# A change to a kernel

A Trainium2 kernel in raw Bass. Each change is traced through the code before it is run; then its result is given, and at the end why.

## The inputs

The reference program's inputs, by name, type and shape:

~~~text
x: float32 [128, 64, 128]
adj: float32 [64, 64]
L0_gnn_W1: float32 [128, 128]
L0_gnn_b1: float32 [128]
L0_gnn_W2: float32 [128, 128]
L0_gnn_b2: float32 [128]
L0_ffn_Wg: float32 [128, 8]
L0_ffn_bg: float32 [8]
L0_ffn_W1: float32 [8, 128, 512]
L0_ffn_b1: float32 [8, 512]
L0_ffn_W2: float32 [8, 512, 128]
L0_ffn_b2: float32 [8, 128]
L1_gnn_Wg0: float32 [128, 128]
L1_gnn_bg0: float32 [128]
L1_gnn_Wg1: float32 [128, 128]
L1_gnn_bg1: float32 [128]
L1_gnn_Wih: float32 [4, 512, 128]
L1_gnn_Whh: float32 [4, 512, 128]
L1_gnn_bih: float32 [4, 512]
L1_gnn_bhh: float32 [4, 512]
L1_ffn_W1: float32 [128, 512]
L1_ffn_b1: float32 [512]
L1_ffn_Wg: float32 [512, 8]
L1_ffn_bg: float32 [8]
L1_ffn_Wd: float32 [8, 512, 128]
L1_ffn_bd: float32 [8, 128]
~~~

## The kernel

This version passes the check below. Parts that the changes do not touch are left out, as marked.

~~~python
from contextlib import ExitStack
import concourse.bass as bass
from concourse import mybir
F32 = mybir.dt.float32
I32 = mybir.dt.int32
BF16 = mybir.dt.bfloat16
ALU = mybir.AluOpType
ACT = mybir.ActivationFunctionType
AX = mybir.AxisListType
ds = bass.ds
P = 128
N = 64
D = 128
B = 128
TILES = B * N // P
GT = 4
GROUPS = TILES // GT
GC = GT * P
HID = 512
C = HID // P
E = 8
EPS = 1e-5
SKIPS = 4
# ... lines 24 to 30 stand in the diff
BIAS_ROWS = SKIPS * GATES + E * C + C + 1
STEPS = N - 2
HALF = N // 2
# ... lines 34 to 40 left out
AHEAD = 8
TINY = 1e-30
NUDGE = 1e-15
HUGE = 1e12
STRETCH = 4.0
# ... lines 46 to 51 stand in the diff
    def __init__(self, eng, sem):
        self.eng, self.sem, self.n = eng, sem, 0
# ... lines 54 to 57 left out
    def put(self, ins):
        ins.then_inc(self.sem, 1)
        self.n += 1
        return self.n
    def need(self, n):
        if n:
            self.eng.wait_ge(self.sem, n)
    def reset(self):
        if self.n:
            self.eng.wait_ge(self.sem, self.n)
            self.eng.sem_inc(self.sem, -self.n)
        self.n = 0
def sweep(eng, step, last=GROUPS):
# ... lines 71 to 83 left out
        def sb(name, shape, dtype=F32):
            return own.enter_context(nc.sbuf_tensor("h_" + name, shape, dtype))
        def col(name, rows=P):
            return sb(name, [rows, 1])[:, :]
        pivot, minus = sb("pivot", [P, P]), sb("minus", [P, N])
        M = sb("M", [N, P])
# ... lines 90 to 92 left out
        half_B, root = sb("half_B", [P, N]), sb("root", [P, N])
        deg, scale, offd = sb("deg", [P, N]), sb("scale", [P, N]), sb("offd", [N, N])
# ... lines 95 to 105 left out
        both, upper_half, lower_half = (sb(n, [P, P], BF16) for n in ("both", "upper_half", "lower_half"))
        swap, below = sb("swap", [P, P]), sb("below", [P, P])
        diag2, coup2, need = sb("diag2", [P, HALF]), sb("coup2", [P, HALF]), sb("need", [P, N])
# ... lines 109 to 119 left out
        rows, rows2 = sb("rows", [BIAS_ROWS, P]), sb("rows2", [SKIPS * GATES, P])
        ps, ident, ones, BDU, BDUT, BDAT = k.ps, k.ident, k.ones, k.BDU, k.BDUT, k.BDAT
# ... lines 122 to 131 left out
        ch, s_load = k.ch, k.s_load
        block = own.enter_context(nc.Block())
# ... lines 134 to 191 left out
            def normalized(g, tiles):
                if g >= 2:
                    pool.wait_ge(s_tokens, g - 1)
                for j in range(tiles):
                    n = g * GT + j
                    last = pool.tensor_scalar(k.ZB[g % 2][:, j * P:(j + 1) * P], k.X[:, n, :], k.mean[:, n:n + 1],
                                              k.rstd[:, n:n + 1], ALU.subtract, ALU.mult)
                last.then_inc(s_z, 1)
# ... lines 200 to 289 left out
            def normalized(g):
                if g >= 2:
                    act.wait_ge(s_tokens, g - 1)
                for j in range(GT // 2, GT):
                    n = g * GT + j
                    last = act.activation(k.ZB[g % 2][:, j * P:(j + 1) * P], k.X[:, n, :], ACT.Identity,
                                          bias=k.vb[:, n:n + 1], scale=k.rstd[:, n:n + 1])
                last.then_inc(s_za, 1)
# ... lines 298 to 662 left out
        last = dve.bn_stats(k.st6[:, ds(g * GT + j, 1), :].rearrange("p a s -> p (a s)"),
                            k.X[:, ds(g * GT + j, 1), :].rearrange("p a d -> p (a d)"))
    last.then_inc(s_stats, 1)
def norm_scale(dve, k, link, s_std, s_std_done):
    me, ve, mo, vo = k.st6[:, :, 1], k.st6[:, :, 2], k.st6[:, :, 4], k.st6[:, :, 5]
# ... lines 668 to 671 left out
    link(dve.scalar_tensor_tensor(out=k.va[:, :], in0=k.va[:, :], scalar=0.25, in1=k.vb[:, :],
                                  op0=ALU.mult, op1=ALU.add))
# ... lines 674 to 687 left out
        last = dve.tensor_scalar(k.ZB[u][:, j * P:(j + 1) * P],
                                 k.X[:, ds(g * GT + j, 1), :].rearrange("p a d -> p (a d)"),
                                 k.mean[:, ds(g * GT + j, 1)], k.rstd[:, ds(g * GT + j, 1)],
                                 ALU.subtract, ALU.mult)
# ... lines 692 to 699 left out
    s_stats, mixed, h_ready, dn_done, o_ready, back_done, added = (
        sem("a_" + n) for n in "stats mixed h dn o back added".split())
# ... lines 702 to 705 left out
        block = own.enter_context(nc.Block())
# ... lines 707 to 726 left out
        def _(act):
            for g in range(GROUPS):
                u = g % 2
                act.wait_ge(mixed, g + 1)
                if g >= 2:
                    act.wait_ge(dn_done, g - 1)
                act.activation(HT[u][:, :], MIX[u][:, :], ACT.Relu, bias=k.b_g0up[:, :]).then_inc(h_ready, 1)
# ... lines 734 to 759 left out
    link(dve.tensor_reduce(out=m, in_=scores, axis=AX.X, op=ALU.max))
# ... lines 761 to 763 left out
    link(dve.tensor_reduce(out=top, in_=t, axis=AX.X, op=ALU.max))
    link(dve.tensor_tensor(out, t, top[:, :, None].to_broadcast([P, tiles, E]), ALU.is_equal))
def rows_of_tiles(dram):
    return dram.rearrange("(t p) d -> p t d", p=P)
# ... lines 768 to 779 left out
    z_ready, turned, turned_sb, logits, logits_sb, s_ex, s_exd = (
        sem("b_z"), sem("b_turned"), sem("b_turned_sb"), sem("b_logits"), sem("b_logits_sb"),
        sem("b_ex"), sem("b_exd"))
    kept = [sem(f"b_kept{u}") for u in range(2)]
    TR, GA = [k.ps[0], k.ps[1]], [k.ps[2], k.ps[3]]
# ... lines 785 to 789 left out
        block = own.enter_context(nc.Block())
        @block.sync
        def _(sp):
            keep_normalized(sp, k, z, z_ready, kept)
# ... lines 794 to 859 left out
def gate1(nc, k, sem, z):
    s_std, s_std_done, z_ready, turned, turned_sb, up, gelu, scores, scores_sb, logits, logits_sb, s_ex, s_exd = (
        sem(f"j_{n}") for n in "std std_done z turned turned_sb up gelu scores scores_sb logits logits_sb ex exd".split())
    kept = [sem(f"j_kept{u}") for u in range(2)]
    TR, UP, SC, GA = k.ps[0:2], k.ps[2:6], k.ps[6], k.ps[7]
    with ExitStack() as own:
        H = [own.enter_context(nc.sbuf_tensor(f"j_H{u}", [P, C, GC], F32)) for u in range(2)]
# ... lines 867 to 870 left out
        block = own.enter_context(nc.Block())
        @block.sync
        def _(sp):
            keep_normalized(sp, k, z, z_ready, kept)
# ... lines 875 to 961 left out
def route(nc, k, sem, tag, choices, slots, block):
    marks, counted, oh_ready, ab_ready, oh_used, listed, placed = (
        sem(f"{tag}_{n}") for n in "marks counted oh ab used listed placed".split())
    n = len(choices)
    cols_, tiles = slots // P, slots // block
    most = B * N // block
    RANK, TOT, LIST, SEATS = k.ps[0], k.ps[1], k.ps[2], k.ps[3]
    s_kept = sem(f"{tag}_kept")
    DEEP = 4
    with ExitStack() as own:
        def mine(name, shape, dtype=F32):
            return own.enter_context(nc.sbuf_tensor(f"{tag}_{name}", shape, dtype))
        M, tot, S, slot, prod = (mine(x, [P, E, TILES]) for x in ("M", "tot", "S", "slot", "prod"))
        ones = mine("ones", [P, E * TILES])
        cnt, nb, end, off = (mine(x, [P, E]) for x in ("cnt", "nb", "end", "off"))
        fill, steps = mine("fill", [P, E, most]), mine("steps", [P, most])
        te, ef = mine("te", [1, tiles, E]), mine("ef", [1, tiles])
        pos = mine("pos", [P, TILES])
        part = mine("part", [P, TILES], I32)
        before_lo = [mine(f"before_lo{c}", [P, TILES]) for c in range(n)]
        hi = [mine(f"hi{c}", [P, TILES]) for c in range(n)]
        above = [mine(f"above{b}", [P, P]) for b in range(DEEP)]
        summed = mine("summed", [P, cols_])
        ohh = [mine(f"ohh{b}", [P, cols_]) for b in range(DEEP)]
        zero = mine("zero", [P, cols_])
        program = own.enter_context(nc.Block())
# ... lines 988 to 990 left out
            def by_expert(buf):
                return buf[:, :, :].rearrange("p t e -> p e t")
# ... lines 993 to 1048 left out
        def _(act):
            act.wait_ge(placed, 1)
            with act.Fori(0, TILES * n // DEEP) as i:
                for b in range(DEEP):
                    t, c = i * (DEEP // n) + b // n, b % n
                    act.wait_ge(oh_used, i * DEEP + (b + 1))
                    act.activation(above[b][:, :], k.irow[:, 0:P], ACT.Sign,
                                   bias=before_lo[c][:, ds(t, 1)]).then_inc(ab_ready, 1)
        @program.tensor
        def _(pe):
            pe.wait_ge(marks, 1)
            pe.matmul(RANK[:, :], k.upper[:, :], M[:, :, :].rearrange("p e t -> p (e t)"), start=True, stop=True)
            pe.matmul(TOT[:, :], k.ones[:, :], M[:, :, :].rearrange("p e t -> p (e t)"),
                      start=True, stop=True).then_inc(counted, 1)
            pe.matmul(LIST[:, 0:cols_], k.ident[:, :], zero[:, :], start=True, stop=False)
            with pe.Fori(0, TILES * n // DEEP) as i:
                for b in range(DEEP):
                    pe.wait_ge(oh_ready, i * DEEP + (b + 1))
                    pe.wait_ge(ab_ready, i * DEEP + (b + 1))
                    pe.matmul(LIST[:, 0:cols_], above[b][:, :], ohh[b][:, :], start=False, stop=False).then_inc(oh_used, 1)
# ... lines 1069 to 1074 stand in the diff
    fetched, stored = ([sem(f"{tag}_{n}{u}") for u in range(2)] for n in ("fetched", "stored"))
    TR, UP, Y = k.ps[0:2], [k.ps[2:4], k.ps[4:6]], k.ps[6:8]
    NT, HALVES = slots // SLOT_TILE, SLOT_TILE // P
    yt = rows_of_tiles(y)
    with ExitStack() as own:
        def mine(name, shape, dtype=F32):
            return [own.enter_context(nc.sbuf_tensor(f"{tag}_{name}{u}", shape, dtype)) for u in range(2)]
        idx = [mine(f"idx{h}_", [P, 1], I32) for h in range(HALVES)]
        Z, ZT, ys = mine("Z", [P, HALVES, P]), mine("ZT", [P, SLOT_TILE]), mine("ys", [P, HALVES, D])
        H = mine("H", [P, C, SLOT_TILE])
        w1, b1 = mine("w1", [P, HID]), mine("b1", [P, C])
        block = own.enter_context(nc.Block())
# ... lines 1087 to 1136 left out
            def turn_out(t, u):
                act.wait_ge(turned, t + 1)
                act.activation(ZT[u][:, :], TR[u][:, 0:SLOT_TILE], ACT.Copy).then_inc(turned_sb, 1)
# ... lines 1140 to 1155 left out
        def _(pe):
            def turn(t, u, r):
                pe.wait_ge(fetched[u], (r + 1) * (16 * HALVES))
                if not (isinstance(t, int) and t < 2):
                    pe.wait_ge(turned_sb, t - 1)
                for h in range(HALVES):
                    last = pe.transpose(TR[u][:, h * P:(h + 1) * P], Z[u][:, h, :], k.ident[:, :])
                last.then_inc(turned, 1)
            def step(t, u, r):
# ... lines 1165 to 1180 left out
                if not first:
# ... lines 1182 to 1192 left out
                    last.then_inc(dn, 1)
            sweep(pe, step, NT)
        @block.sync
        def _(sp):
            def step(t, u, r):
                if isinstance(t, int) and t == NT:
                    return
                sp.wait_ge(y_ready, t + 1)
                sp.dma_start(yt[:, ds(t * HALVES, HALVES), :], ys[u][:, :, :]).then_inc(stored[u], 16)
# ... lines 1202 to 1207 stand in the diff
        if n >= FETCHES:
            pool.wait_ge(used, n + 1 - FETCHES)
        for f in range(2):
            t, c = tile_of(n, f)
            pool.indirect_dma_start(Y[b][f][:, :], None, y,
                                    bass.IndirectOffsetOnAxis(ap=k.seat[c][:, t:t + 1], axis=0)
                                    ).then_inc(fetched[b], 16)
def combine1(nc, k, sem, y, out_tok):
    used, s_out = (sem(f"v_{n}") for n in "used out".split())
    fetched = [sem(f"v_fetched{b}") for b in range(FETCHES)]
    STEPS_ = TILES // 2
    with ExitStack() as own:
        Y = [[own.enter_context(nc.sbuf_tensor(f"v_Y{u}{f}", [P, D], F32)) for f in range(2)] for u in range(FETCHES)]
        block = own.enter_context(nc.Block())
        @block.gpsimd
        def _(pool):
            fetch_rows(pool, k, y, Y, fetched, used, lambda s, f: (s * 2 + f, 0), STEPS_)
        @block.vector
        def _(dve):
            with dve.Fori(0, STEPS_ // FETCHES) as i:
                for b in range(FETCHES):
                    dve.wait_ge(fetched[b], i * 32 + 32)
                    for f in range(2):
                        t = i * (2 * FETCHES) + (2 * b + f)
                        xt = k.X[:, ds(t, 1), :].rearrange("p a d -> p (a d)")
                        last = dve.scalar_tensor_tensor(out=xt, in0=Y[b][f][:, :], scalar=k.W1[:, ds(t, 1)],
                                                        in1=xt, op0=ALU.mult, op1=ALU.add)
                    last.then_inc(used, 1)
        @block.sync
        def _(sp):
            with sp.Fori(0, STEPS_) as s:
                sp.wait_ge(used, s + 1)
                sp.dma_start(out_tok[:, ds(s * 2, 2), :], k.X[:, ds(s * 2, 2), :]).then_inc(s_out, 16)
            sp.wait_ge(s_out, 16 * STEPS_)
def inverse_root(dve, link, k, v, out, bits, half, t):
    link(dve.tensor_scalar(bits.bitcast(I32), v.bitcast(I32), 1, None, ALU.logical_shift_right))
    link.put(dve.tensor_scalar(half, v, -0.5, None, ALU.mult))
    link(dve.tensor_scalar(out.bitcast(I32), bits.bitcast(I32), -1.0, SEED, ALU.mult, ALU.add))
    for _ in range(3):
        link(dve.tensor_tensor(t, out, half, ALU.mult))
        link(dve.tensor_tensor(t, t, out, ALU.mult))
        link(dve.scalar_tensor_tensor(out=out, in0=t, scalar=1.5, in1=out, op0=ALU.add, op1=ALU.mult))
def gnn1(nc, k, sem, y):
# ... lines 1251 to 1256 stand in the diff
    with ExitStack() as own:
        def pair(name):
            return [own.enter_context(nc.sbuf_tensor(f"d_{name}{u}", [P, GC], F32)) for u in range(2)]
# ... lines 1260 to 1273 stand in the diff
                                            ).then_inc(fetched[b], 16)
        @block.vector
# ... lines 1276 to 1307 stand in the diff
                if g >= 2:
                    dve.wait_ge(mix2, g - 1)
                tt_(O[u][:, :].rearrange("p (t d) -> p t d", d=D), DN[:, :].rearrange("p (t d) -> p t d", d=D),
# ... lines 1311 to 1391 stand in the diff
                        c = slice(j * P, (j + 1) * P)
                        last = pe.matmul(MIX[u][:, c], k.ZB[u][:, c], k.BDAT[:, :], start=True, stop=True)
                    last.then_inc(mixed, 1)
# ... lines 1395 to 1402 left out
                if g < GROUPS:
# ... lines 1404 to 1406 left out
                    pe.matmul(UP[:, :], k.w_g1[:, 0, :], k.ZS[u][:, :], start=True, stop=False)
                    pe.matmul(UP[:, :], k.b_g1a[:, :], k.adjsum[:, :], start=False, stop=True).then_inc(up, 1)
# ... lines 1409 to 1418 stand in the diff
                        pe.wait_ge(o_ready, g)
                    for j in range(GT):
                        c = slice(j * P, (j + 1) * P)
                        last = pe.matmul(DN[:, c], HT[u][:, c], k.w_g1[:, 1, :], start=True, stop=True)
                    last.then_inc(dn, 1)
# ... lines 1424 to 1427 left out
def lstm(nc, k, sem):
    fed, gated, cell, tanh_c, hid = sem("e_fed"), sem("e_gated"), sem("e_cell"), sem("e_tanhc"), sem("e_hid")
# ... lines 1430 to 1432 left out
        gi, gf, gg, go, cs, tcs, hs = (own_sb(n) for n in ("gi", "gf", "gg", "go", "cs", "tc", "hs"))
        tmp = own_sb("tmp")
        gates = [gi, gf, gg, go]
        block = own.enter_context(nc.Block())
# ... lines 1437 to 1519 left out
    copied, turned, added, s_stats = sem("f_copied"), sem("f_turned"), sem("f_added"), sem("f_stats")
    with nc.Block() as block:
        @block.scalar
        def _(act):
            def step(g, u, r):
                if isinstance(g, int) and g == GROUPS:
                    return
                if not (isinstance(g, int) and g < 2):
                    act.wait_ge(turned, g - 1)
                act.activation(k.ZS[u][:, :].rearrange("h (b t) -> h b t", t=N),
                               sequences(k.BIG, g).rearrange("h t b -> h b t"), ACT.Copy).then_inc(copied, 1)
            sweep(act, step)
# ... lines 1532 to 1559 left out
def gnn_ffn_kernel(nc, x, adj, g0_W1, g0_b1, g0_W2, g0_b2, f0_Wg, f0_bg, f0_W1, f0_b1, f0_W2, f0_b2,
# ... lines 1561 to 1563 left out
    with ExitStack() as ctx:
        def sb(name, shape, dtype=F32):
            return ctx.enter_context(nc.sbuf_tensor(name, shape, dtype))
        def sem(name):
            return ctx.enter_context(nc.semaphore(name))
        ps = [ctx.enter_context(nc.psum_tensor(f"ps{i}", [P, GC], F32)) for i in range(8)]
        X = sb("X", [P, TILES, D])
        BIG = sb("BIG", [P, B * N])
        k = Shared()
        k.ps, k.X, k.BIG = ps, X, BIG
# ... lines 1574 to 1580 stand in the diff
        k.w_dn1 = sb("w_dn1", [P, E, C, D])
        k.w_ihT = sb("w_ihT", [P, SKIPS * GATES, P])
        k.w_hhT = sb("w_hhT", [P, SKIPS * GATES, P])
        k.bias_cols = sb("bias_cols", [P, BIAS_ROWS])
        k.b_lstm = k.bias_cols[:, 0:SKIPS * GATES]
        k.b_up0 = k.bias_cols[:, SKIPS * GATES:SKIPS * GATES + E * C]
# ... lines 1587 to 1593 left out
        k.b_dn0 = sb("b_dn0", [P, E, D])
        k.b_dn1 = sb("b_dn1", [P, E, D])
        k.ident = sb("ident", [P, P])
        k.ones = sb("ones", [P, P])
# ... lines 1598 to 1601 left out
        k.ga, k.gb, k.gm, k.gs = (sb(n, [P, GT]) for n in ("ga", "gb", "gm", "gs"))
        k.irow = sb("irow", [P, IROW])
        k.token = sb("token", [P, TILES])
        k.upper = sb("upper", [P, P])
        k.jump = sb("jump", [P, P])
        k.prio = sb("prio", [P, E])
        k.LG = sb("LG", [P, TILES, E])
        k.K1, k.K2 = sb("K1", [P, TILES, E]), sb("K2", [P, TILES, E])
# ... lines 1610 to 1616 stand in the diff
        k.ZS = [sb(f"ZS{u}", [P, GC]) for u in range(2)]
        A = sb("A", [N, P])
# ... lines 1619 to 1628 stand in the diff
                (k.b_gate1[:, :], everywhere(f1_bg))]
        rest += [(k.w_dn0[:, e, :, :], f0_W2[e].rearrange("(c p) d -> p c d", p=P)) for e in range(E)]
        rest += [(k.w_dn1[:, e, :, :], f1_Wd[e].rearrange("(c p) d -> p c d", p=P)) for e in range(E)]
        rest += [(buf[:, :, :].rearrange("p e d -> p (e d)"), everywhere(b.rearrange("e d -> (e d)")))
                 for buf, b in ((k.b_dn0, f0_b2), (k.b_dn1, f1_bd))]
# ... lines 1634 to 1643 left out
        early = []
        def early_sem(name):
            early.append(nc.alloc_semaphore(name=name))
            return early[-1]
        spectrum(nc, k, early_sem, A, {"adj": adj, "rows": rows_of, "raw": raw_of, "rest": rest}, x_tok)
        nc.clear_and_free_semaphores(early)
        nc.all_engine_barrier()
        z0, z1 = (nc.dram_tensor(f"z{u}", (B * N, D), F32, kind="Internal").ap() for u in range(2))
        y0 = nc.dram_tensor("y0", (SLOTS0, D), F32, kind="Internal").ap()
# ... lines 1653 to 1660 stand in the diff
        gate1(nc, k, sem, z1)
        route(nc, k, sem, "t", [k.K1], SLOTS1, P)
        experts(nc, k, sem, "g", z1, y1, SLOTS1, k.w_up1, None, k.w_dn1, k.b_up1, k.b_dn1)
# ... lines 1664 to 1669 left out
def kernel(**inputs):
# ... lines 1671 to 1676 left out
    for name in _INS:
        a = _np.ascontiguousarray(inputs[name])
        arrays[f"in_{name}_dram"] = a
        args.append(nc.dram_tensor(f"in_{name}_dram", a.shape, _mybir.dt.from_np(a.dtype), kind="ExternalInput").ap())
    for i, (shape, dtype) in enumerate(_OUTS):
        dt = _mybir.dt.from_np(_np.dtype(dtype))
        args.append(nc.dram_tensor(f"out_{i}_dram", shape, dt, kind="ExternalOutput").ap())
# ... lines 1684 to 1686 left out
~~~

## The check

Each version is built for the chip and then run in the instruction-level simulator with its race detector on. The run must end, and the outputs must be finite and agree with the reference within bounds. A version can fail by a data race, a semaphore race, a deadlock, NaN or inf, wrong values, a read of memory that it has not written, or a refusal by the build. The simulator fills memory that was never written with NaN and refuses most reads of bytes that still belong to an earlier tile. The race detector takes semaphore waits and drains, with what follows from them, as order. Queue order serves between TensorE's matmuls and transposes, except in the row-tile case below; on another engine it does not order a compute instruction's write after an earlier compute instruction's read, whatever the distance. It also counts as data races, when nothing orders them, two engines on one PSUM bank and 32-partition quadrant, reads included; two matmuls from different row tiles of one tiling mode into one bank and quadrant; and two Pool instructions in which different Q7 cores both read or both write the same 16 partitions, the cores being counted from each operand's start partition. A wait on an engine's compute instruction covers its earlier compute instructions. Most reads of SBUF or PSUM bytes last written under another tensor's name are refused, padding included.

## Change 1, to the kernel above

~~~diff
--- before.py
+++ after.py
@@ -24,7 +24,10 @@
 GATES = 4
 FETCHES = GT
 SLOT_TILE = 2 * P
-SLOTS0 = (2 * B * N + E * (SLOT_TILE - 1)) // SLOT_TILE * SLOT_TILE
+SHARES = 2
+SHARE = TILES // SHARES
+REGION = -(-((2 * SHARE * P + E * (P - 1)) // P * P) // SLOT_TILE) * SLOT_TILE // P
+SLOTS0 = SHARES * REGION * P
 SLOTS1 = -(-((B * N + E * (P - 1)) // P * P) // SLOT_TILE) * SLOT_TILE
 CONSTS = 11 + E
 IROW = max(SLOTS0 // P, P)
@@ -46,6 +49,10 @@
 NOW = STEPS // 2
 EARLY = (PASSES - 1) * (len(LEAVES) - 2)
 AT_ROOT = GROUPS - 1
+Z_RING, Z_SEMS = 64, 8
+Z_FIRST = 112
+Y_RING = 6
+LAG = 40
 class Shared:
     pass
 class Chain:
@@ -1069,6 +1076,129 @@
             pe.matmul(LIST[:, 0:cols_], k.ident[:, :], zero[:, :], start=False, stop=True).then_inc(listed, 1)
             pe.wait_ge(s_kept, 1)
             pe.matmul(SEATS[:, 0:cols_], k.jump[:, :], summed[:, :], start=True, stop=True).then_inc(listed, 1)
+def route_shares(nc, k, sem):
+    marks, counted, oh_ready, ab_ready, oh_used, listed, placed = (
+        sem(f"r_{n}") for n in "marks counted oh ab used listed placed".split())
+    choices = [k.K1, k.K2]
+    n = len(choices)
+    cols_ = SLOTS0 // P
+    most = SHARE
+    S_E = SHARES * E
+    RANK, TOT, LIST, SEATS = k.ps[0], k.ps[1], k.ps[2], k.ps[3]
+    s_kept = sem("r_kept")
+    DEEP = 4
+    TURNS = SHARE * n // DEEP
+    with ExitStack() as own:
+        def mine(name, shape, dtype=F32):
+            return own.enter_context(nc.sbuf_tensor(f"r_{name}", shape, dtype))
+        M, tot, S, slot, prod = (mine(x, [P, S_E, SHARE]) for x in ("M", "tot", "S", "slot", "prod"))
+        ones = mine("ones", [P, E * TILES])
+        cnt, nb, end, off = (mine(x, [P, S_E]) for x in ("cnt", "nb", "end", "off"))
+        fill, steps = mine("fill", [P, S_E, most]), mine("steps", [P, most])
+        te, ef = mine("te", [1, cols_, E]), mine("ef", [1, cols_])
+        pos = mine("pos", [P, TILES])
+        part = mine("part", [P, TILES], I32)
+        before_lo = [mine(f"before_lo{c}", [P, TILES]) for c in range(n)]
+        hi = [mine(f"hi{c}", [P, TILES]) for c in range(n)]
+        above = [mine(f"above{b}", [P, P]) for b in range(DEEP)]
+        summed = mine("summed", [P, cols_])
+        ohh = [mine(f"ohh{b}", [P, REGION]) for b in range(DEEP)]
+        zero = mine("zero", [P, cols_])
+        program = own.enter_context(nc.Block())
+        @program.vector
+        def _(dve):
+            link = Chain(dve, k.ch)
+            def by_expert(buf):
+                return buf[:, :, :].rearrange("p (h t) e -> p h e t", t=SHARE)
+            def by_share(buf):
+                return buf[:, :, :].rearrange("p (h e) t -> p h e t", e=E)
+            link(dve.memset(zero[:, :], 0.0))
+            for h in range(SHARES):
+                last = dve.tensor_tensor(by_share(M)[:, h], by_expert(choices[0])[:, h], by_expert(choices[1])[:, h], ALU.add)
+            last.then_inc(marks, 1)
+            link(dve.memset(ones[:, :], 1.0))
+            link(dve.tensor_scalar(steps[:, :], k.irow[:, 0:most], float(P), None, ALU.mult))
+            dve.wait_ge(counted, 1)
+            flat = "p e t -> p (e t)"
+            link(dve.tensor_copy(tot[:, :, :].rearrange(flat), TOT[:, :]))
+            link(dve.tensor_tensor_scan(S[:, :, :].rearrange(flat), ones[:, :], tot[:, :, :].rearrange(flat), 0.0,
+                                        ALU.mult, ALU.add))
+            link(dve.tensor_copy(cnt[:, 0:1], S[:, 0, SHARE - 1:SHARE]))
+            link(dve.tensor_tensor(cnt[:, 1:S_E], S[:, 1:S_E, SHARE - 1], S[:, 0:S_E - 1, SHARE - 1], ALU.subtract))
+            link(dve.tensor_tensor(fill[:, :, :], cnt[:, :, None].to_broadcast([P, S_E, most]),
+                                   steps[:, None, :].to_broadcast([P, S_E, most]), ALU.is_gt))
+            link(dve.tensor_reduce(out=nb[:, :], in_=fill[:, :, :], axis=AX.X, op=ALU.add))
+            for h in range(SHARES):
+                of = slice(h * E, (h + 1) * E)
+                link(dve.tensor_tensor_scan(end[:, of], ones[:, 0:E], nb[:, of], float(h * REGION), ALU.mult, ALU.add))
+            link(dve.tensor_tensor(off[:, :], end[:, :], nb[:, :], ALU.subtract))
+            link(dve.scalar_tensor_tensor(out=off[:, :], in0=off[:, :], scalar=float(P), in1=cnt[:, :],
+                                          op0=ALU.mult, op1=ALU.add))
+            link(dve.tensor_tensor(off[:, :], off[:, :], S[:, :, SHARE - 1], ALU.subtract))
+            link(dve.tensor_tensor(S[:, :, :], S[:, :, :], tot[:, :, :], ALU.subtract))
+            link(dve.tensor_tensor(slot[:, :, :], S[:, :, :], RANK[:, :].rearrange("p (e t) -> p e t", t=SHARE),
+                                   ALU.add))
+            link(dve.tensor_tensor(slot[:, :, :], slot[:, :, :], off[:, :, None].to_broadcast([P, S_E, SHARE]), ALU.add))
+            for c in range(n):
+                for h in range(SHARES):
+                    link(dve.tensor_tensor(by_share(prod)[:, h], by_share(slot)[:, h], by_expert(choices[c])[:, h], ALU.mult))
+                link(dve.tensor_reduce(out=pos[:, :].rearrange("p (h t) -> p h t", t=SHARE),
+                                       in_=by_share(prod).rearrange("p h e t -> p h t e"), axis=AX.X, op=ALU.add))
+                link(dve.tensor_copy(k.seat[c][:, :], pos[:, :]))
+                link(dve.tensor_scalar(part[:, :], k.seat[c][:, :], P - 1, None, ALU.bitwise_and))
+                link(dve.tensor_scalar(before_lo[c][:, :], part[:, :], -1.0, 0.5, ALU.mult, ALU.add))
+                link(dve.tensor_scalar(part[:, :], k.seat[c][:, :], P.bit_length() - 1, None,
+                                       ALU.logical_shift_right))
+                link(dve.tensor_copy(hi[c][:, :], part[:, :]))
+            for h in range(SHARES):
+                of = slice(h * REGION, (h + 1) * REGION)
+                link(dve.tensor_tensor(te[:, of, :], k.irow[0:1, of, None].to_broadcast([1, REGION, E]),
+                                       end[0:1, None, h * E:(h + 1) * E].to_broadcast([1, REGION, E]), ALU.is_ge))
+            link(dve.tensor_reduce(out=ef[:, :], in_=te[:, :, :], axis=AX.X, op=ALU.add))
+            link(dve.tensor_scalar(ef[:, :], ef[:, :], float(E - 1), None, ALU.min))
+            link(dve.tensor_copy(k.expert[:, :], ef[:, :]))
+            link.reset()
+            dve.sem_inc(placed, 1)
+            dve.sem_inc(oh_used, DEEP)
+            for h in range(SHARES):
+                with dve.Fori(0, TURNS) as i:
+                    for b in range(DEEP):
+                        t, c = i * (DEEP // n) + (h * SHARE + b // n), b % n
+                        dve.wait_ge(oh_used, i * DEEP + (h * TURNS * DEEP + b + 1))
+                        dve.tensor_scalar(ohh[b][:, :], k.irow[:, h * REGION:(h + 1) * REGION], hi[c][:, ds(t, 1)],
+                                          k.token[:, ds(t, 1)], ALU.is_equal, ALU.mult).then_inc(oh_ready, 1)
+            dve.wait_ge(listed, 1)
+            dve.tensor_copy(summed[:, :], LIST[:, 0:cols_]).then_inc(s_kept, 1)
+            dve.wait_ge(listed, 2)
+            link(dve.tensor_copy(k.sitter[:, 0:cols_], SEATS[:, 0:cols_]))
+            link.reset()
+        @program.scalar
+        def _(act):
+            act.wait_ge(placed, 1)
+            for h in range(SHARES):
+                with act.Fori(0, TURNS) as i:
+                    for b in range(DEEP):
+                        t, c = i * (DEEP // n) + (h * SHARE + b // n), b % n
+                        act.wait_ge(oh_used, i * DEEP + (h * TURNS * DEEP + b + 1))
+                        act.activation(above[b][:, :], k.irow[:, 0:P], ACT.Sign,
+                                       bias=before_lo[c][:, ds(t, 1)]).then_inc(ab_ready, 1)
+        @program.tensor
+        def _(pe):
+            pe.wait_ge(marks, 1)
+            pe.matmul(RANK[:, :], k.upper[:, :], M[:, :, :].rearrange("p e t -> p (e t)"), start=True, stop=True)
+            pe.matmul(TOT[:, :], k.ones[:, :], M[:, :, :].rearrange("p e t -> p (e t)"),
+                      start=True, stop=True).then_inc(counted, 1)
+            pe.matmul(LIST[:, 0:cols_], k.ident[:, :], zero[:, :], start=True, stop=False)
+            for h in range(SHARES):
+                with pe.Fori(0, TURNS) as i:
+                    for b in range(DEEP):
+                        pe.wait_ge(oh_ready, i * DEEP + (h * TURNS * DEEP + b + 1))
+                        pe.wait_ge(ab_ready, i * DEEP + (h * TURNS * DEEP + b + 1))
+                        pe.matmul(LIST[:, h * REGION:(h + 1) * REGION], above[b][:, :], ohh[b][:, :],
+                                  start=False, stop=False).then_inc(oh_used, 1)
+            pe.matmul(LIST[:, 0:cols_], k.ident[:, :], zero[:, :], start=False, stop=True).then_inc(listed, 1)
+            pe.wait_ge(s_kept, 1)
+            pe.matmul(SEATS[:, 0:cols_], k.jump[:, :], summed[:, :], start=True, stop=True).then_inc(listed, 1)
 def experts(nc, k, sem, tag, z, y, slots, w_up_all, w_up, w_dn, b_up, b_dn):
     w_ready, turned, turned_sb, up, gelu, dn, y_ready, copied = (
         sem(f"{tag}_{n}") for n in "w turned turned_sb up gelu dn y copied".split())
@@ -1202,6 +1332,187 @@
             sweep(sp, step, NT)
             sp.wait_ge(stored[0], 16 * ((NT + 1) // 2))
             sp.wait_ge(stored[1], 16 * (NT // 2))
+def scale_of(dve, link, k, r, bits, half, root):
+    tt_, ts_, stt = dve.tensor_tensor, dve.tensor_scalar, dve.scalar_tensor_tensor
+    a, b, m = k.va[:, r], k.vb[:, r], k.mean[:, r]
+    me, ve, mo, vo = (k.st6[:, r, n] for n in (1, 2, 4, 5))
+    link.need(link.n)
+    got_even = link.put(tt_(a, me, mo, ALU.subtract))
+    got_both = link.put(tt_(b, ve, vo, ALU.add))
+    link.put(tt_(m, me, mo, ALU.add))
+    link.need(got_both)
+    got_sum = link.put(ts_(b, b, 1.0 / D, EPS, ALU.mult, ALU.add))
+    link.need(got_even)
+    link(tt_(a, a, a, ALU.mult))
+    link.need(got_sum)
+    link(stt(out=a, in0=a, scalar=0.25, in1=b, op0=ALU.mult, op1=ALU.add))
+    inverse_root(dve, link, k, a, k.rstd[:, r], bits, half, root)
+    return stt(out=k.mean[:, r], in0=m, scalar=-0.5, in1=k.rstd[:, r], op0=ALU.mult, op1=ALU.mult)
+def combined(dve, link, k, n, rows):
+    link(dve.scalar_tensor_tensor(out=k.X[:, n, :], in0=rows[0][:, :], scalar=k.W1[:, n:n + 1], in1=k.X[:, n, :],
+                                  op0=ALU.mult, op1=ALU.add))
+    return dve.scalar_tensor_tensor(out=k.X[:, n, :], in0=rows[1][:, :], scalar=k.W2[:, n:n + 1], in1=k.X[:, n, :],
+                                    op0=ALU.mult, op1=ALU.add)
+def experts_in(nc, k, sem, z, y, w_up):
+    b_ready, turned, turned_sb, up, gelu, dn, y_ready, used = (
+        sem("c_" + n) for n in "b turned turned_sb up gelu dn y used".split())
+    z_in = [sem(f"c_z{b}") for b in range(Z_SEMS)]
+    y_in = [sem(f"c_y{b}") for b in range(Y_RING)]
+    w_in = [sem(f"c_w{b}") for b in range(3)]
+    stored = [sem(f"c_stored{u}") for u in range(2)]
+    TR, UP, Y = k.ps[0:2], [k.ps[2:4], k.ps[4:6]], k.ps[6:8]
+    HALVES = SLOT_TILE // P
+    NT, PER = SLOTS0 // SLOT_TILE, C * HALVES
+    FIRST = NT // SHARES
+    yt = rows_of_tiles(y)
+    with ExitStack() as own:
+        def mine(name, shape, count=2):
+            return [own.enter_context(nc.sbuf_tensor(f"c_{name}{u}", shape, F32)) for u in range(count)]
+        ZT, ys, H = mine("ZT", [P, SLOT_TILE]), mine("ys", [P, HALVES, D]), mine("H", [P, C, SLOT_TILE])
+        w1 = [mine(f"w1_{b}_", [P, HID]) for b in range(3)]
+        b1 = [mine(f"b1_{b}_", [P, C]) for b in range(2)]
+        rows = [mine(f"rows{b}_", [P, D]) for b in range(Y_RING)]
+        block = own.enter_context(nc.Block())
+        def seats(n):
+            return k.BIG[:, n % Z_RING * P:(n % Z_RING + 1) * P]
+        @block.gpsimd
+        def _(pool):
+            def fetch(n):
+                if n >= Z_RING:
+                    pool.wait_ge(turned, (n - Z_RING) // HALVES + 1)
+                if n >= Z_SEMS:
+                    pool.wait_ge(z_in[n % Z_SEMS], 16 * (n // Z_SEMS))
+                pool.indirect_dma_start(seats(n), None, z, bass.IndirectOffsetOnAxis(ap=k.sitter[:, n:n + 1], axis=0)
+                                        ).then_inc(z_in[n % Z_SEMS], 16)
+            for n in range(Z_FIRST):
+                fetch(n)
+            for u in range(2):
+                pool.wait_ge(stored[u], 16 * (FIRST // 2))
+            for m in range(SHARE):
+                if m >= Y_RING:
+                    pool.wait_ge(used, m + 1 - Y_RING)
+                for c in range(2):
+                    pool.indirect_dma_start(rows[m % Y_RING][c][:, :], None, y,
+                                            bass.IndirectOffsetOnAxis(ap=k.seat[c][:, m:m + 1], axis=0)
+                                            ).then_inc(y_in[m % Y_RING], 16)
+                if Z_FIRST + m < NT * HALVES:
+                    fetch(Z_FIRST + m)
+        @block.sync
+        def _(sp):
+            def weights(t):
+                if t >= 3:
+                    sp.wait_ge(up, (t - 2) * PER)
+                for h in range(HALVES):
+                    e = sp.value_load(k.expert[0:1, t * HALVES + h:t * HALVES + h + 1], min_val=0, max_val=E - 1)
+                    sp.dma_start(w1[t % 3][h][:, :], w_up[ds(e, 1), :, :].rearrange("a d h -> (a d) h")).then_inc(w_in[t % 3], 16)
+            def store(t):
+                sp.wait_ge(y_ready, t + 1)
+                sp.dma_start(yt[:, t * HALVES:(t + 1) * HALVES, :], ys[t % 2][:, :, :]).then_inc(stored[t % 2], 16)
+            weights(0)
+            weights(1)
+            for t in range(NT):
+                if t + 2 < NT:
+                    weights(t + 2)
+                if t >= 1:
+                    store(t - 1)
+            store(NT - 1)
+            for u in range(2):
+                sp.wait_ge(stored[u], 16 * (NT // 2))
+        @block.vector
+        def _(dve):
+            link = Chain(dve, k.ch)
+            b2 = k.b_dn0[:, :, :].rearrange("p e d -> p (e d)")
+            es = {}
+            def biases(t):
+                es[t] = [dve.value_load(k.expert[0:1, t * HALVES + h:t * HALVES + h + 1], min_val=0, max_val=E - 1)
+                         for h in range(HALVES)]
+                if t >= 2:
+                    dve.wait_ge(gelu, (t - 1) * PER)
+                for h in range(HALVES):
+                    last = dve.tensor_copy(b1[t % 2][h][:, :], k.b_up0[:, ds(es[t][h] * C, C)])
+                last.then_inc(b_ready, 1)
+            def bias_out(t):
+                dve.wait_ge(dn, t + 1)
+                if t >= 2:
+                    dve.wait_ge(stored[t % 2], 16 * (t // 2))
+                for h in range(HALVES):
+                    last = dve.tensor_tensor(ys[t % 2][:, h, :], Y[t % 2][:, h * D:(h + 1) * D],
+                                             b2[:, ds(es[t][h] * D, D)], ALU.add)
+                last.then_inc(y_ready, 1)
+            def combine(m):
+                dve.wait_ge(y_in[m % Y_RING], 32 * (m // Y_RING + 1))
+                combined(dve, link, k, m, rows[m % Y_RING]).then_inc(used, 1)
+            def stats(m):
+                dve.wait_ge(used, m + 1)
+                link.put(dve.bn_stats(k.st6[:, m, :], k.X[:, m, :]))
+            biases(0)
+            for t in range(NT + 1):
+                if t + 1 < NT:
+                    biases(t + 1)
+                if t >= 1:
+                    bias_out(t - 1)
+                if 0 <= t - LAG < SHARE:
+                    combine(t - LAG)
+                if 0 <= t - LAG - 1 < SHARE:
+                    stats(t - LAG - 1)
+            link.reset()
+        @block.scalar
+        def _(act):
+            def turn_out(t):
+                act.wait_ge(turned, t + 1)
+                act.activation(ZT[t % 2][:, :], TR[t % 2][:, 0:SLOT_TILE], ACT.Copy).then_inc(turned_sb, 1)
+            turn_out(0)
+            for t in range(NT):
+                u = t % 2
+                act.wait_ge(b_ready, t + 1)
+                if t >= 2:
+                    act.wait_ge(dn, t - 1)
+                for c in range(C):
+                    for h in range(HALVES):
+                        act.wait_ge(up, t * PER + (c * HALVES + h + 1))
+                        act.activation(H[u][:, c, h * P:(h + 1) * P],
+                                       UP[u][c // 2][:, c % 2 * SLOT_TILE + h * P:c % 2 * SLOT_TILE + (h + 1) * P],
+                                       ACT.Gelu, bias=b1[u][h][:, c:c + 1]).then_inc(gelu, 1)
+                if t + 1 < NT:
+                    turn_out(t + 1)
+        @block.tensor
+        def _(pe):
+            w2 = k.w_dn0[:, :, :, :].rearrange("p e c d -> p (e c d)")
+            def turn(t):
+                for h in range(HALVES):
+                    n = t * HALVES + h
+                    pe.wait_ge(z_in[n % Z_SEMS], 16 * (n // Z_SEMS + 1))
+                if t >= 2:
+                    pe.wait_ge(turned_sb, t - 1)
+                for h in range(HALVES):
+                    last = pe.transpose(TR[t % 2][:, h * P:(h + 1) * P], seats(t * HALVES + h), k.ident[:, :])
+                last.then_inc(turned, 1)
+            turn(0)
+            for t in range(NT + 1):
+                u = t % 2
+                if t < NT:
+                    pe.wait_ge(turned_sb, t + 1)
+                    pe.wait_ge(w_in[t % 3], 16 * HALVES * (t // 3 + 1))
+                    if t >= 2:
+                        pe.wait_ge(gelu, (t - 1) * PER)
+                    for c in range(C):
+                        for h in range(HALVES):
+                            pe.matmul(UP[u][c // 2][:, c % 2 * SLOT_TILE + h * P:c % 2 * SLOT_TILE + (h + 1) * P],
+                                      w1[t % 3][h][:, c * P:(c + 1) * P], ZT[u][:, h * P:(h + 1) * P],
+                                      start=True, stop=True).then_inc(up, 1)
+                if t + 1 < NT:
+                    turn(t + 1)
+                if t >= 1:
+                    es = [pe.value_load(k.expert[0:1, (t - 1) * HALVES + h:(t - 1) * HALVES + h + 1], min_val=0, max_val=E - 1)
+                          for h in range(HALVES)]
+                    pe.wait_ge(gelu, t * PER)
+                    if t >= 3:
+                        pe.wait_ge(y_ready, t - 2)
+                    for h in range(HALVES):
+                        for c in range(C):
+                            last = pe.matmul(Y[1 - u][:, h * D:(h + 1) * D], H[1 - u][:, c, h * P:(h + 1) * P],
+                                             w2[:, ds(es[h] * (C * D) + c * D, D)], start=(c == 0), stop=(c == C - 1))
+                    last.then_inc(dn, 1)
 def fetch_rows(pool, k, y, Y, fetched, used, tile_of, turns):
     for n in range(turns):
         b = n % FETCHES
@@ -1251,6 +1562,7 @@
     (scaled, z_ready, mixed, mixed_sb, up, h_ready, dn, o_ready, mix2, h2, used, fed, gated, cell, tanh_c, hid) = (
         sem("d_" + n) for n in
         "scaled z mixed mixed_sb up h dn o mix2 h2 used fed gated cell tanhc hid".split())
+    early = GROUPS // SHARES
     fetched = [sem(f"d_fetched{b}") for b in range(AHEAD)]
     MIX, UP, DN, MIX2, GATE = [k.ps[0], k.ps[7]], k.ps[1], k.ps[2], k.ps[3], k.ps[4:7]
     USED = [0, 2, 3]
@@ -1260,14 +1572,14 @@
         Y = [[own.enter_context(nc.sbuf_tensor(f"d_Y{b}{f}", [P, D], F32)) for f in range(2)] for b in range(AHEAD)]
         O, HT, HS, gi, gg, go, cs, tcs = (pair(n) for n in "O H HS gi gg go cs tc".split())
         gates = {0: gi, 2: gg, 3: go}
-        bits, half, root = (own.enter_context(nc.sbuf_tensor(f"d_{n}", [P, GT], F32)) for n in ("bits", "half", "root"))
+        bits, half, root = (own.enter_context(nc.sbuf_tensor(f"d_{n}", [P, SHARE], F32)) for n in ("bits", "half", "root"))
         block = own.enter_context(nc.Block())
         @block.gpsimd
         def _(pool):
-            for n in range(TILES):
-                b = n % AHEAD
-                if n >= AHEAD:
-                    pool.wait_ge(used, n + 1 - AHEAD)
+            for m in range(TILES - SHARE):
+                b, n = m % AHEAD, SHARE + m
+                if m >= AHEAD:
+                    pool.wait_ge(used, m + 1 - AHEAD)
                 for f in range(2):
                     pool.indirect_dma_start(Y[b][f][:, :], None, y,
                                             bass.IndirectOffsetOnAxis(ap=k.seat[f][:, n:n + 1], axis=0)
@@ -1276,32 +1588,16 @@
         def _(dve):
             link = Chain(dve, k.ch)
             tt_, ts_, stt = dve.tensor_tensor, dve.tensor_scalar, dve.scalar_tensor_tensor
-            def combine(n):
-                b = n % AHEAD
-                dve.wait_ge(fetched[b], 32 * (n // AHEAD + 1))
-                link(stt(out=k.X[:, n, :], in0=Y[b][0][:, :], scalar=k.W1[:, n:n + 1], in1=k.X[:, n, :],
-                         op0=ALU.mult, op1=ALU.add))
-                stt(out=k.X[:, n, :], in0=Y[b][1][:, :], scalar=k.W2[:, n:n + 1], in1=k.X[:, n, :],
-                    op0=ALU.mult, op1=ALU.add).then_inc(used, 1)
-            def stats(n):
-                dve.wait_ge(used, n + 1)
-                link.put(dve.bn_stats(k.st6[:, n, :], k.X[:, n, :]))
-            def scale(g):
-                r = slice(g * GT, (g + 1) * GT)
-                me, ve, mo, vo = (k.st6[:, r, n] for n in (1, 2, 4, 5))
-                link.need(link.n)
-                got_even = link.put(tt_(k.ga[:, :], me, mo, ALU.subtract))
-                got_both = link.put(tt_(k.gb[:, :], ve, vo, ALU.add))
-                link.put(tt_(k.gm[:, :], me, mo, ALU.add))
-                link.need(got_both)
-                got_sum = link.put(ts_(k.gb[:, :], k.gb[:, :], 1.0 / D, EPS, ALU.mult, ALU.add))
-                link.need(got_even)
-                link(tt_(k.ga[:, :], k.ga[:, :], k.ga[:, :], ALU.mult))
-                link.need(got_sum)
-                link(stt(out=k.ga[:, :], in0=k.ga[:, :], scalar=0.25, in1=k.gb[:, :], op0=ALU.mult, op1=ALU.add))
-                inverse_root(dve, link, k, k.ga[:, :], k.rstd[:, r], bits[:, :], half[:, :], root[:, :])
-                stt(out=k.mean[:, r], in0=k.gm[:, :], scalar=-0.5, in1=k.rstd[:, r],
-                    op0=ALU.mult, op1=ALU.mult).then_inc(scaled, 1)
+            def combine(m):
+                b = m % AHEAD
+                dve.wait_ge(fetched[b], 32 * (m // AHEAD + 1))
+                combined(dve, link, k, SHARE + m, Y[b]).then_inc(used, 1)
+            def stats(m):
+                dve.wait_ge(used, m + 1)
+                link.put(dve.bn_stats(k.st6[:, SHARE + m, :], k.X[:, SHARE + m, :]))
+            def scale(first, groups):
+                t, w = first * GT, groups * GT
+                scale_of(dve, link, k, slice(t, t + w), bits[:, 0:w], half[:, 0:w], root[:, 0:w]).then_inc(scaled, groups)
             def add_bias(g):
                 u = g % 2
                 dve.wait_ge(dn, g + 1)
@@ -1311,81 +1607,97 @@
                     k.b_g1b[:, None, :].to_broadcast([P, GT, D]), ALU.add).then_inc(o_ready, 1)
             def new_cell(g):
                 u = g % 2
-                dve.wait_ge(gated, g + 1)
+                dve.wait_ge(gated, g * 3 + 2)
                 if g >= 2:
                     dve.wait_ge(tanh_c, g - 1)
                 tt_(cs[u][:, :], gi[u][:, :], gg[u][:, :], ALU.mult).then_inc(cell, 1)
             def new_state(g):
                 u = g % 2
+                dve.wait_ge(gated, g * 3 + 3)
                 dve.wait_ge(tanh_c, g + 1)
                 tt_(sequences(k.BIG, g).rearrange("h t b -> h b t"), go[u][:, :].rearrange("h (b t) -> h b t", t=N),
                     tcs[u][:, :].rearrange("h (b t) -> h b t", t=N), ALU.mult).then_inc(hid, 1)
+            scale(0, early)
+            done, scaled_to = 0, early
             for g in range(GROUPS + 3):
-                for j in range(GT):
-                    if g < GROUPS:
-                        combine(g * GT + j)
-                        stats(g * GT + j)
+                for j in range(3):
+                    if g >= 2 and done < TILES - SHARE:
+                        combine(done)
+                        stats(done)
+                        done += 1
                     if j == 0 and g >= 3:
                         new_state(g - 3)
-                if g < GROUPS:
-                    scale(g)
                 if 1 <= g <= GROUPS:
                     add_bias(g - 1)
+                if scaled_to < GROUPS and done >= (scaled_to + 2 - early) * GT:
+                    scale(scaled_to, 2)
+                    scaled_to += 2
                 if 2 <= g <= GROUPS + 1:
                     new_cell(g - 2)
             link.reset()
             dve.wait_ge(hid, GROUPS)
         @block.scalar
         def _(act):
-            def normalized(g):
+            def normalized(g, tiles):
                 u = g % 2
-                act.wait_ge(scaled, g + 1)
-                if g >= 2:
-                    act.wait_ge(mixed, g - 1)
-                for j in range(GT):
+                for j in tiles:
                     n = g * GT + j
                     last = act.activation(k.ZB[u][:, j * P:(j + 1) * P], k.X[:, n, :], ACT.Identity,
                                           bias=k.mean[:, n:n + 1], scale=k.rstd[:, n:n + 1])
                 last.then_inc(z_ready, 1)
-            def gate(g):
-                u = g % 2
-                act.wait_ge(fed, g + 1)
+            def gate(g, n):
+                act.wait_ge(fed, g * 3 + n + 1)
+                j = USED[n]
+                act.activation(gates[j][g % 2][:, :], GATE[n][:, :], ACT.Tanh if j == 2 else ACT.Sigmoid,
+                               bias=k.b_lstm[:, j:j + 1]).then_inc(gated, 1)
+            def new_tanh(g):
+                act.wait_ge(cell, g + 1)
                 if g >= 2:
                     act.wait_ge(hid, g - 1)
-                for n, j in enumerate(USED):
-                    last = act.activation(gates[j][u][:, :], GATE[n][:, :], ACT.Tanh if j == 2 else ACT.Sigmoid,
-                                          bias=k.b_lstm[:, j:j + 1])
-                last.then_inc(gated, 1)
-            normalized(0)
-            for g in range(GROUPS + 1):
+                act.activation(tcs[g % 2][:, :], cs[g % 2][:, :], ACT.Tanh).then_inc(tanh_c, 1)
+            act.wait_ge(scaled, 2)
+            normalized(0, range(GT))
+            normalized(1, range(GT))
+            for g in range(GROUPS + 2):
                 u = g % 2
                 if g < GROUPS:
                     act.wait_ge(mixed, g + 1)
                     if g >= 2:
                         act.wait_ge(up, g - 1)
                     act.activation(k.ZS[u][:, :], MIX[u][:, :], ACT.Copy).then_inc(mixed_sb, 1)
-                if g >= 1:
+                if 1 <= g <= GROUPS:
                     act.wait_ge(mix2, g)
                     if g >= 3:
-                        act.wait_ge(fed, g - 2)
+                        act.wait_ge(fed, (g - 2) * 3)
                     act.activation(HS[1 - u][:, :], MIX2[:, :], ACT.Relu).then_inc(h2, 1)
+                if g >= 2:
+                    new_tanh(g - 2)
+                ahead = g + 2 < GROUPS
+                if ahead:
+                    act.wait_ge(scaled, g + 3)
+                    normalized(g + 2, range(2))
                 if g < GROUPS:
                     act.wait_ge(up, g + 1)
                     if g >= 2:
                         act.wait_ge(dn, g - 1)
                     act.activation(HT[u][:, :], UP[:, :], ACT.Relu).then_inc(h_ready, 1)
-                if g < GROUPS - 1:
-                    normalized(g + 1)
-                if g >= 1:
-                    gate(g - 1)
-                    act.wait_ge(cell, g)
-                    act.activation(tcs[1 - u][:, :], cs[1 - u][:, :], ACT.Tanh).then_inc(tanh_c, 1)
+                if 1 <= g <= GROUPS:
+                    if g >= 3:
+                        act.wait_ge(hid, g - 2)
+                    gate(g - 1, 0)
+                if ahead:
+                    normalized(g + 2, range(2, 3))
+                if 1 <= g <= GROUPS:
+                    gate(g - 1, 1)
+                    gate(g - 1, 2)
+                if ahead:
+                    normalized(g + 2, range(3, 4))
         @block.tensor
         def _(pe):
             for g in range(GROUPS + 1):
                 u = g % 2
                 if g < GROUPS:
-                    pe.wait_ge(z_ready, g + 1)
+                    pe.wait_ge(z_ready, g + 1 if g < 2 else 2 + 3 * (g - 1))
                     if g >= 2:
                         pe.wait_ge(mixed_sb, g - 1)
                     for j in range(GT):
@@ -1409,10 +1721,9 @@
                 if g >= 1:
                     pe.wait_ge(h2, g)
                     if g >= 2:
-                        pe.wait_ge(gated, g - 1)
+                        pe.wait_ge(gated, (g - 1) * 3)
                     for n, j in enumerate(USED):
-                        last = pe.matmul(GATE[n][:, :], k.w_ihT[:, j, :], HS[1 - u][:, :], start=True, stop=True)
-                    last.then_inc(fed, 1)
+                        pe.matmul(GATE[n][:, :], k.w_ihT[:, j, :], HS[1 - u][:, :], start=True, stop=True).then_inc(fed, 1)
                 if g < GROUPS:
                     pe.wait_ge(h_ready, g + 1)
                     if g >= 1:
@@ -1574,7 +1885,6 @@
         k.w_g0 = sb("w_g0", [P, 2, D])
         k.w_g1 = sb("w_g1", [P, 2, D])
         k.w_gate0 = sb("w_gate0", [P, E])
-        k.w_up0 = sb("w_up0", [P, E, HID])
         k.w_dn0 = sb("w_dn0", [P, E, C, D])
         k.w_up1 = sb("w_up1", [P, HID])
         k.w_gate1 = sb("w_gate1", [P, C, P // C])
@@ -1610,7 +1920,7 @@
         k.W1, k.W2 = sb("W1", [P, TILES]), sb("W2", [P, TILES])
         k.seat = [sb(f"seat{u}", [P, TILES], I32) for u in range(2)]
         k.sitter = sb("sitter", [P, SLOTS0 // P], I32)
-        k.expert = sb("expert", [1, max(SLOTS0 // SLOT_TILE, SLOTS1 // P)], I32)
+        k.expert = sb("expert", [1, SLOTS0 // P], I32)
         k.st6 = sb("st6", [P, TILES, 6])
         k.mean, k.rstd, k.va, k.vb = (sb(n, [P, TILES]) for n in ("mean", "rstd", "va", "vb"))
         k.ZB = [sb(f"ZB{u}", [P, GC]) for u in range(2)]
@@ -1619,10 +1929,8 @@
         k.s_load, k.ch = sem("s_load"), sem("ch")
         def everywhere(v):
             return v.rearrange("(o d) -> o d", o=1).to_broadcast([P, v.shape[0]])
-        up0 = f0_W1.rearrange("e d h -> d e h")
         rest = [(k.w_g0[:, 0, :], g0_W1), (k.w_g0[:, 1, :], g0_W2), (k.b_g0dn[:, :], everywhere(g0_b2)),
                 (k.w_gate0[:, :], f0_Wg), (k.b_gate0[:, :], everywhere(f0_bg)),
-                (k.w_up0[:, :, :], up0),
                 (k.w_g1[:, 0, :], g1_W0), (k.w_g1[:, 1, :], g1_W1),
                 (k.b_g1a[:, :], g1_b0.rearrange("(o d) -> o d", o=1)), (k.b_g1b[:, :], everywhere(g1_b1)),
                 (k.w_up1[:, :], f1_W1), (k.w_gate1[:, :, 0:E], f1_Wg.rearrange("(c p) e -> p c e", p=P)),
@@ -1653,8 +1961,8 @@
         y1 = nc.dram_tensor("y1", (SLOTS1, D), F32, kind="Internal").ap()
         layer_gnn0(nc, k, sem)
         gate0(nc, k, sem, z0)
-        route(nc, k, sem, "r", [k.K1, k.K2], SLOTS0, SLOT_TILE)
-        experts(nc, k, sem, "c", z0, y0, SLOTS0, None, k.w_up0, k.w_dn0, k.b_up0, k.b_dn0)
+        route_shares(nc, k, sem)
+        experts_in(nc, k, sem, z0, y0, f0_W1)
         gnn1(nc, k, sem, y0)
         lstm(nc, k, sem)
         add_back(nc, k, sem)
~~~

### Trace

1. Hunks in order.
- Constants: `SHARES`=2, `SHARE`=32, `REGION`, `SLOTS0`; `Z_RING`=64, `Z_SEMS`=8, `Z_FIRST`=112, `Y_RING`=6, `LAG`=40.
- New `route_shares`: ps0 to ps3, per-share slot lists, semaphores `r_*`.
- New `scale_of`, `combined`: scratch moves from `ga/gb/gm` to `k.va`, `k.vb`, `k.mean`.
- New `experts_in`: TR = ps0 and ps1, UP = [ps2, ps3] and [ps4, ps5], Y = ps6 and ps7; Z ring in `k.BIG`; `w1`, `b1`, `rows`; semaphores `c_*`.
- `gnn1`: `early`, wider `bits/half/root`, pool fetches only tiles 32 to 63, new vector and scalar order, `fed` and `gated` count 3 per group, `z_ready` count changes.
- Main: `w_up0` removed, `k.expert` resized, the two calls replaced.

2. Constants. TILES = 64, GROUPS = 16. 2·32·128 + 8·127 = 9208; //128·128 = 9088; rounded up to 256 gives 9216; REGION = 72. SLOTS0 = 18432, cols_ = 144, NT = 72, PER = 8, FIRST = 36, TURNS = 16. `S_E*SHARE` = 512 fills RANK and TOT exactly; `ones` is 512 wide. A share needs at most (8192 + 8·127)//128 = 71 blocks, within 72.

3. `route_shares`, `zero`. `link(dve.memset(zero…))` precedes the `tensor_tensor` that increments `marks`, and PE waits `marks` ≥ 1 before reading `zero`; a wait on an engine's compute instruction covers its earlier compute instructions. `M` is written per share, disjoint, with the increment on the last.

4. The one-hot loop. `oh_used` starts at DEEP = 4. For h=0, i=0, b=0 the wait is 1; for h=1, i=0, b=0 it is 65, which means 61 matmuls done, and matmul 60 is the last user of `ohh[0]`. The PE waits use the same numbering. LIST accumulates in columns h·72 onward after one `start=True` over 0:144, so the bits are set. `k.irow` is 144 wide, enough for `h * REGION:(h + 1) * REGION`. DVE reads LIST only after `listed` ≥ 1 and SEATS after `listed` ≥ 2.

5. `experts_in`, Z ring. `fetch(n)` for n ≥ 64 waits `turned` ≥ (n−64)//2 + 1, the turn that read seat n−64. For n=8 it waits `z_in[0]` ≥ 16 before issuing the second DMA on that semaphore, so one DMA is in flight per semaphore. PE waits 16·(n//8+1) for the same n. No overwrite of an unread seat.

6. Can `Z_FIRST` deadlock? `fetch(111)` needs `turned` ≥ 24, reachable from seats already fetched. Pool then waits `stored[u]` ≥ 16·18, tiles 0 to 35 stored, which needs seats 0 to 71 plus a few turns ahead, all fetched. `combine(0)` comes at t = 40. Pool at m=6 waits `used` ≥ 1 and has by then fetched up to seat 117 (t = 58). `combine(m)` at t = 40+m needs `dn` from tile 39+m, seats up to about 83+2m, against 112+m−1 fetched: at m = 28, 139 against 139; later the ring's limit 143 binds, and y fetches run up to 5 ahead of `used`. Progress holds.

7. The UP banks. PE issues, per t:
`pe.matmul(UP[u][c // 2][:, c % 2 * SLOT_TILE + h * P: …]).then_inc(up, 1)`, one increment per matmul. For t=0, u=0:
- (c0,h0): ps2 columns 0:128, `up` = 1
- (c0,h1): ps2 columns 128:256, `up` = 2
- (c1,h0): ps2 columns 256:384, `up` = 3
- (c1,h1): ps2 columns 384:512, `up` = 4
- c2 and c3: ps3, `up` = 5 to 8.

Each `ps{i}` is [128, 512] fp32, 2 KiB per partition, one bank, and every output spans all 128 partitions.

8. ACT for t=0 waits `act.wait_ge(up, t * PER + (c * HALVES + h + 1))`, which is 1 for (c0,h0), then reads ps2 columns 0:128 with Gelu. Is that read ordered against matmuls 2, 3 and 4, which write ps2? The wait covers matmul 1 and earlier only. The other waits ACT has passed are `turned` ≥ 1 (from `turn(0)`, before the matmuls) and `b_ready` ≥ 1 (from DVE's `biases(0)`, which has no PE wait). In the other direction PE has no wait between the eight matmuls; its waits `turned_sb`, `w_in` and, for t ≥ 2, `gelu` ≥ (t−1)·8 all come before the first and concern tile t−2. So the ScalarE read and the TensorE writes of ps2 are unordered. The Trainium skill, "PSUM — Partial Sum Buffer", states that two engines on one bank and quadrant collide even at disjoint columns, and the check counts that as a data race. A safe wait for ps2 would be 4, and the code waits 1, 2, 3. It recurs for ps3 at 5, 6, 7, and for every t.

9. Is ACT held back enough in practice to hide it? Even if PE finishes all eight first, the detector takes order from waits and drains, with what follows from them, not from timing; no drain stands between these two, and the value waited for is met by the increment of matmul 1. The finding does not depend on schedule.

10. Remaining banks in `experts_in`. TR[t%2]: `turn(t)` waits `turned_sb` ≥ t−1; `turn_out` waits for the last transpose. Y[1−u]: PE waits `y_ready` ≥ t−2, the bias step of tile t−3; DVE waits `dn` ≥ t+1 after all eight matmuls. The h=1 group's `start=True` comes after the h=0 group has closed. These close.

11. Weights. `weights(t)` waits `up` ≥ (t−2)·8, tile t−3 done, before refilling `w1[t % 3]`; PE waits 32·(t//3+1) for both halves. `b1[t % 2]` is rewritten after `gelu` ≥ (t−1)·8. `H[u]` is rewritten after `dn` ≥ t−1.

12. The y gather. Pool's indirect read names all of `y` while stores of tiles 36 and later continue, but share 0's seats lie below 72·128 = 9216, which the `stored` waits cover. How the detector sizes an indirect read the Trainium skill does not say; this comes after t = 35, far later than step 8. The loop gives `combine` m = 0 to 31 (t = 71) and `stats` up to t = 72, m = 31: complete. The fully unrolled `value_load` calls could strain registers; that is builder behaviour the printed lines do not decide.

13. `gnn1`. `scale(0, 8)` raises `scaled` to 8; combines run 3 per g from g=2, so `done` = 9 at g=4 gives `scale(8, 2)`; 32 are done by g=12, `scaled` = 16. ACT's wait g+3 reaches 16 at g=13. `z_ready` is 2 after the prologue and gains 3 per group; group 2 is complete at 5 = 2+3·1. `normalized(g+2)` overwrites ZB[u] after `mixed` ≥ g+1. `gate(g, n)` reads GATE[n], a separate bank each, after `fed` ≥ 3g+n+1; PE rewrites after `gated` ≥ 3(g−1). In `scale_of`, `m` aliases `k.mean[:, r]` in place, with its write covered by later link waits. No fault found here.

14. Weighing. Routing closes on its waits. The first certain fault is in `experts_in` at t=0: the first Gelu reads ps2 after `up` ≥ 1 while matmuls 2 to 4 write the same bank and quadrants with nothing ordering them. A build refusal over registers is possible and unproven; the y gather is later and uncertain. The forecast is a data race, a PSUM bank conflict between TensorE and ScalarE.

Verdict before the run: it fails with a data race (chance of passing: 4 in 100).

### Result

The version failed with a data race.

~~~text
PsumBankConflict: PSUM bank conflict (core 0): Activation READ(ps2) and the earlier PE WRITE(ps2) both use PSUM bank 2, partitions 0-31, and nothing orders them: the earlier instruction is PE instruction #842 and engine Activation is only synchronized with PE instructions through #839.
Prior Instruction I-15892 :  PE Matmult out=[dt.float32@ps2_set+384:[[512, 128], [1, 128]]] in=[dt.float32@c_ZT0_set+128:[[256, 128], [1, 128]], dt.float32@c_w1_0_1_set+128:[[512, 128], [1, 128]]] start_tensor_calc=True stop_tensor_calc=True tile_size=(128, 128) tile_position=(0, 0)  update:S[c_up]++1
Current Instruction I-14447 : ACT Activation wait:S[c_up]>=1 out=[dt.float32@c_H0_set:[[1024, 128], [1, 128]]] in=[dt.float32@ps2_set:[[512, 128], [1, 128]], dt.float32@c_b1_0_0_set:[[4, 128], [1, 1]], 1, 0] func=ActivationFunctionType.Gelu  update:S[c_gelu]++1
~~~

## Trying a fix

Step 8 found this fault. The message's ACT Activation is its first Gelu: it waits `c_up` >= 1 and reads ps2 at column 0. Its PE write at `ps2_set+384`, #842 against synchronization through #839, is matmul (c1,h1), the fourth increment. Each wait must cover its whole bank: 4 or 8 per tile.

~~~diff
--- before.py
+++ after.py
@@ -1470,5 +1470,5 @@
                 for c in range(C):
                     for h in range(HALVES):
-                        act.wait_ge(up, t * PER + (c * HALVES + h + 1))
+                        act.wait_ge(up, t * PER + (c // 2 + 1) * 2 * HALVES)
                         act.activation(H[u][:, c, h * P:(h + 1) * P],
                                        UP[u][c // 2][:, c % 2 * SLOT_TILE + h * P:c % 2 * SLOT_TILE + (h + 1) * P],
~~~

The waits become 4 for the first bank and 8 for the second, so each Gelu follows all writes of its bank; the existing `gelu` wait orders reuse two tiles later. PE needs no Gelu of the same tile within its eight matmuls, so no deadlock arises, and no count or space changes. The main risk is a hidden fault: the gather from `y` during later stores, or the new order in `gnn1`. A pass is likely. Chance of passing: 79 in 100.

The patched version passed the check.

The run confirms the new waits and shows no second fault; the patched version was not run on a chip. The patch cures the fault: each Gelu now waits for all four matmuls of its bank. It gives up only the overlap of a bank's Gelus with that bank's remaining matmuls, so Gelus on `ps2` may still overlap matmuls into `ps3`. The printed code shows no other place to mend.

## Why change 1 failed

The rule comes from the Trainium skill, "PSUM — Partial Sum Buffer": a TensorE write and a ScalarE read on one bank and 32-partition quadrant collide even at disjoint columns. The matching lines of `experts` before the change are left out, so what protected them is not printed. A chip would be harmed as well when the two accesses overlap: the same page reports an error status and mostly wrong data for the reader (not run here).

The trace in hindsight. Steps 7 and 8 decided it, with the right bank and wait values. Step 6 is false in "139 against 139": `combine(m)` at t = 40+m waits on `dn` for tile 39+m, behind `turn(41+m)`, so it needs seats to 83+2m, and Pool can fetch to 112+m+5, capped at 143, before needing that combine: 139 against 143 at m = 28. The 143 is the last seat (`NT * HALVES` - 1), not a limit of the ring. Its conclusion stands.

Step 8 is false in saying that PE's waits on `turned_sb` and `w_in` concern tile t−2: `turned_sb` ≥ t+1 and `w_in` concern tile t, and only the `gelu` wait concerns tile t−2. Its finding stands, since all three come before the first matmul.

The failing version built, which settles the register doubt of step 12. The patched version passed, so the check found no race in that step's gather from `y` either. Step 13 rested on the left-out call of `link` and on PE waits left out of `gnn1`; the passing run agrees with its conclusion.

To carry over. Where a reader of PSUM waits on a count of matmuls, map each matmul's output to its bank and quadrants. Check that every matmul that writes the bank and quadrant being read is either covered by the reader's wait or ordered after the read by a wait of its own. Covering only the matmul that wrote the columns being read is not enough.
